# A change to a kernel

A Trainium2 kernel in raw Bass. Each change is traced through the code before it is run; then its result is given, and at the end why.

## The reference

~~~python
import numpy as np
import jax
import jax.numpy as jnp
def _softmax(x, axis=-1):
    return jax.nn.softmax(x, axis=axis)
def _gelu(x):
    return jax.nn.gelu(x, approximate=True)
def _silu(x):
    return jax.nn.silu(x)
def _sigmoid(x):
    return jax.nn.sigmoid(x)
def _layernorm(x, axis=-1, eps=1e-05):
    m = jnp.mean(x, axis=axis, keepdims=True)
    v = jnp.var(x, axis=axis, keepdims=True)
    return (x - m) / jnp.sqrt(v + eps)
def _scatter_add(tgt, idx, src, axis=0):
    return tgt.at[idx].add(src)
def _segment_sum(src, seg, n):
    return jax.ops.segment_sum(src, seg, n)
kernel_name = 'mk_adj_preln_d1_adj_r2_539ac5'
def setup_inputs(seed: int=0):
    np.random.seed(seed)
    _w = jnp.asarray
    def _rec_inputs():
        import jax
        import jax.numpy as jnp
        _gk = jax.random.key(seed)
        x = -0.0002928 + 1 * jax.random.normal(jax.random.fold_in(_gk, 1), (4096, 256), jnp.float32)
        _a = jax.random.bernoulli(jax.random.fold_in(_gk, 2), 0.00390625, (4096, 4096))
        adj = _a.astype(jnp.int32)
        return (x, adj)
    x, adj = _rec_inputs()
    def _L0_gnn_setup():
        import jax, jax.numpy as jnp
        import numpy as np
        N = 4096
        IN_F = 256
        OUT_F = 256
        ALPHA = 0.2
        NEG_INF = -9000000000000000.0
        key = jax.random.key(seed)
        k1, k2, k3, k4, k5 = jax.random.split(key, 5)
        x = jax.random.normal(k1, (N, IN_F), dtype=jnp.float32)
        adj = jax.random.randint(k2, (N, N), 0, 2, dtype=jnp.int32)
        W = jax.random.normal(k3, (OUT_F, IN_F), dtype=jnp.float32) / np.sqrt(IN_F)
        a1 = jax.random.normal(k4, (OUT_F,), dtype=jnp.float32) / np.sqrt(2 * OUT_F)
        a2 = jax.random.normal(k5, (OUT_F,), dtype=jnp.float32) / np.sqrt(2 * OUT_F)
        return {'x': x, 'adj': adj, 'W': W, 'a1': a1, 'a2': a2}
    _L0_gnn_all = _L0_gnn_setup()
    _L0_gnn_in = {k: v for k, v in _L0_gnn_all.items() if k in ('W', 'a1', 'a2')}
    del _L0_gnn_all
    return {'x': x, 'adj': adj, 'L0_gnn_W': _L0_gnn_in['W'], 'L0_gnn_a1': _L0_gnn_in['a1'], 'L0_gnn_a2': _L0_gnn_in['a2']}
def reference(x, adj, L0_gnn_W, L0_gnn_a1, L0_gnn_a2):
    import jax
    import jax.numpy as jnp
    def _L0_gnn_ref(x, adj, W, a1, a2):
        import jax, jax.numpy as jnp
        import numpy as np
        N = 4096
        IN_F = 256
        OUT_F = 256
        ALPHA = 0.2
        NEG_INF = -9000000000000000.0
        h = x @ W.T
        src = h @ a1
        dst = h @ a2
        e = jax.nn.leaky_relu(src[:, None] + dst[None, :], negative_slope=ALPHA)
        e = jnp.where(adj == 0, jnp.float32(NEG_INF), e)
        attention = jax.nn.softmax(e, axis=1)
        h_prime = attention @ h
        return h_prime
    h = jnp.maximum(_layernorm(x, axis=-1), 0.0)
    x = x + _L0_gnn_ref(h, adj, L0_gnn_W, L0_gnn_a1, L0_gnn_a2)
    return x
_drawn_inputs = setup_inputs
def setup_inputs(seed=0):
    import zlib
    import numpy as np
    out = dict(_drawn_inputs(seed))
    spreads = {}
    factors = {'L0_gnn_a1': 4.192}
    for name, (base, spread) in spreads.items():
        noise = np.random.default_rng([zlib.crc32(name.encode()), seed]).standard_normal(out[name].shape)
        drawn = base * np.exp(spread * noise) if base else spread * noise
        out[name] = jnp.asarray(drawn.astype(out[name].dtype))
    for name, factor in factors.items():
        out[name] = (out[name] * factor).astype(out[name].dtype)
    return out
~~~

## The kernel

This version passes the check below. Lines that stand in the diff are not repeated here, as marked.

~~~python
# ... lines 1 to 10 stand in the diff
    FW = F + 2
    FD = F + 1
    EPS = 1e-5
    W_PARTS = (slice(0, F), slice(F, FW))
    RB = 8
    NG = T // RB
    WG = RB * P
    HALF = RB // 2
    U = 8
    Q = T // U
    R = 4
    AHEAD = 2
    XB = 4
    CT = 512 // P
    CW = CT * P
    HN_UP = 2.0 ** 11
    W_UP = 2.0 ** 15
    P_UP = 2.0 ** 15
    H_DOWN = 2.0 ** -15
    ONE_UP = 2.0 ** 14
    H_UP = HN_UP * W_UP * H_DOWN
    ctx = ExitStack()
    with ctx:
        def sb(name, shape, dt=fp32):
            return ctx.enter_context(nc.sbuf_tensor(name, shape, dt))
        def sem(name):
            return ctx.enter_context(nc.semaphore(name))
        x_sb = sb("x_sb", [P, T, F])
        h_sb = sb("h_sb", [P, T, FW])
        v_sb = sb("v_sb", [P, T, 2, F + 2], fp16)
        c_row = sb("c_row", [P, N])
        adj_sb = sb("adj_sb", [P, R, WG], u32)
        p_sb = sb("p_sb", [P, R, WG])
        p_hi = sb("p_hi", [P, R, WG], fp16)
        p_lo = sb("p_lo", [P, R, WG], fp16)
        rows_sb = sb("rows_sb", [P, RB, FD])
        ident = sb("ident", [P, P])
        ones = sb("ones", [P, P])
        w_nat = sb("w_nat", [P, KC, F])
        w_f = sb("w_f", [P, KC, FW])
        w_hi = sb("w_hi", [P, KC, FW], fp16)
        w_lo = sb("w_lo", [P, KC, FW], fp16)
        a_sb = sb("a_sb", [P, KC, 2])
        squares = sb("squares", [P, KC, F])
        squares_a = sb("squares_a", [P, KC, 2])
        sumsq = sb("sumsq", [P, 2])
        norms = sb("norms", [P, 2])
        inv_norms = sb("inv_norms", [P, 2])
# ... lines 59 to 65 stand in the diff
        moments = sb("moments", [P, T, 2])
        eps_sb = sb("eps_sb", [P, 1])
        std = sb("std", [P, T])
        rstd = sb("rstd", [P, T])
        shift = sb("shift", [P, T])
        hn_sb = sb("hn_sb", [P, R, F])
        hnt_hi = sb("hnt_hi", [P, R, F], fp16)
        hnt_lo = sb("hnt_lo", [P, R, F], fp16)
        d_part = sb("d_part", [P, 1])
# ... lines 75 to 91 stand in the diff
        wa_done = sem("wa_done")
        sumsq_ready = sem("sumsq_ready")
        sumsq_summed = sem("sumsq_summed")
        wa_kept = sem("wa_kept")
        norms_ready = sem("norms_ready")
        w_scale_ready = sem("w_scale_ready")
# ... lines 98 to 111 stand in the diff
        h_done = sem("h_done")
        h_kept = sem("h_kept")
        d_part_ready = sem("d_part_ready")
        d_turned = sem("d_turned")
        d_one_ready = sem("d_one_ready")
        d_spread = sem("d_spread")
        exp_bias_ready = sem("exp_bias_ready")
# ... lines 119 to 128 stand in the diff
        v_ones_ready = sem("v_ones_ready")
        weights_ready = sem("weights_ready")
        p_hi_ready = sem("p_hi_ready")
        p_lo_ready = sem("p_lo_ready")
        slot_free = sem("slot_free")
        rows_done = sem("rows_done")
        rows_kept = sem("rows_kept")
        den_ready = sem("den_ready")
        inv_den_ready = sem("inv_den_ready")
        out_ready = sem("out_ready")
        last_stored = sem("last_stored")
        rows_free = sem("rows_free")
        c_all_turned = sem("c_all_turned")
        c_turned_kept = sem("c_turned_kept")
        c_flat_stored = sem("c_flat_stored")
        c_row_loaded = sem("c_row_loaded")
        out_stored = [sem(f"out_stored{k}") for k in range(RB)]
        x_v = x.rearrange("(t p) f -> p t f", p=P)
        w_v = w.rearrange("(c p) k -> p c k", p=P)
        w_tv = w_t.rearrange("(c p) o -> p c o", p=P)
        out_v = out.rearrange("(t p) f -> p t f", p=P)
        edges = adj_t.bitcast(u32)
# ... lines 151 to 163 stand in the diff
                sp.dma_start(adj_sb[:, u % R, :], edges[bass.ds(t * P, P), bass.ds(g * WG, WG)])\
                  .then_inc(adj_loaded[u % R], 16)
            def load_tiles(g, q, first):
                for u in range(U):
                    if u >= R or not first:
                        sp.wait_ge(weights_ready, g * T + q * U + (u - R + 1))
                    load_edges(u, q * U + u, g)
            load_tiles(0, 0, True)
            sp.wait_ge(c_turned_kept, 1)
            sp.dma_start(c_flat, c_turned[:]).then_inc(c_flat_stored, 16)
            sp.wait_ge(c_flat_stored, 16)
            sp.dma_start(c_row[:, WG:N], c_flat.rearrange("t p -> (t p)")[WG:N].partition_broadcast(P))\
              .then_inc(c_row_loaded, 16)
            with sp.Fori(1, Q) as q:
                load_tiles(0, q, False)
            with sp.Fori(1, NG) as g:
                with sp.Fori(0, Q) as q:
                    load_tiles(g, q, False)
            for k in range(RB):
                sp.wait_ge(out_ready, (NG - 1) * RB + k + 1)
                sp.dma_start(out_v[:, (NG - 1) * RB + k, :], rows_sb[:, k, 0:F]).then_inc(last_stored, 16)
            sp.wait_ge(last_stored, 16 * RB)
        @block.gpsimd
        def _(pool):
            nc.gpsimd.memset(ones[:], 1.0).then_inc(consts_ready, 1)
            nc.gpsimd.memset(eps_sb[:], EPS / HN_UP ** 2).then_inc(consts_ready, 1)
            pool.wait_ge(consts_ready, 2)
            nc.gpsimd.affine_select(out=ident[:], in_=ones[:], compare_op=ALU.is_equal, fill=0.0,
# ... lines 192 to 197 stand in the diff
                nc.gpsimd.tensor_tensor(v_sb[:, bass.ds(t, 1), 1, 0:F], h_sb[:, bass.ds(t, 1), 0:F],
                                        v_sb[:, bass.ds(t, 1), 0, 0:F], ALU.subtract).then_inc(v_lo_odd_ready, 1)
            with pool.Fori(0, NG - 1) as g:
                for k in range(RB):
                    pool.wait_ge(out_ready, g * RB + (k + 1))
                    pool.dma_start(out_v[:, bass.ds(g * RB + k, 1), :], rows_sb[:, k:k + 1, 0:F])\
                        .then_inc(out_stored[k], 16)
                for k in range(RB):
                    pool.wait_ge(out_stored[k], g * 16 + 16)
                    pool.sem_inc(rows_free, 1)
        @block.scalar
        def _(act):
            def std_of(m):
                act.wait_ge(moments_ready, (m + 1) * XB)
                nc.scalar.activation(std[:, m * XB:(m + 1) * XB], moments[:, m * XB:(m + 1) * XB, 1], ACT.Sqrt,
                                     bias=eps_sb[:, 0:1], scale=HN_UP ** -2).then_inc(std_ready, 1)
            def keep_h(t):
                act.wait_ge(h_done, t + 1)
                nc.scalar.activation(h_sb[:, t, :], ps[:, bank_h + t % 2, 0:FW], ACT.Copy, scale=H_DOWN)\
                    .then_inc(h_kept, 1)
            def normalise_odd(t):
                act.wait_ge(shift_ready, t // XB + 1)
                if t >= R:
                    act.wait_ge(hn_turned, t - R + 1)
# ... lines 222 to 265 stand in the diff
                nc.scalar.activation(p_hi[:, u % R, :], p_sb[:, u % R, :], ACT.Copy, scale=p_scale[:, bass.ds(t, 1)])\
                    .then_inc(p_hi_ready, 1)
            def split_first_halves():
                for part, ready, done in ((slice(0, CW), half_weights_ready, half_hi_ready),
# ... lines 270 to 289 stand in the diff
                tiles_group0(q, False)
            with act.Fori(1, NG) as g:
                for u in range(U):
                    if u == AHEAD:
                        keep_rows(g - 1)
                    split_hi(u, u, g * T)
                with act.Fori(1, Q) as q:
                    for u in range(U):
                        split_hi(u, q * U + u, g * T + q * U)
        @block.vector
        def _(dve):
            steps = [0]
            def link(instruction):
                steps[0] += 1
                instruction.then_inc(dve_step, 1)
                dve.wait_ge(dve_step, steps[0])
            def stats_of(t):
                if t % XB == 0:
                    dve.wait_ge(x_loaded[t // XB], 16)
                nc.vector.bn_stats(stats[:, t, :], x_sb[:, t, :]).then_inc(stats_ready, 1)
            def gather(t):
                dve.wait_ge(stats_ready, t + 1)
                nc.vector.bn_aggr(moments[:, t, :], stats[:, t, :]).then_inc(moments_ready, 1)
            def rstd_of(m):
                dve.wait_ge(std_ready, m + 1)
                batch = slice(m * XB, (m + 1) * XB)
                nc.vector.reciprocal(rstd[:, batch], std[:, batch]).then_inc(rstd_ready, 1)
                dve.wait_ge(rstd_ready, m + 1)
                nc.vector.scalar_tensor_tensor(out=shift[:, batch], in0=moments[:, batch, 0], scalar=-1.0,
# ... lines 319 to 366 stand in the diff
                    split_hn_lo(t - 1)
# ... lines 368 to 379 stand in the diff
                part = slice(m * CW, (m + 1) * CW)
                dve.wait_ge(c_exp_ready, m + 1)
                link(nc.vector.tensor_scalar(c_row[:, part], c_row[:, part], 1.0, None, ALU.min))
# ... lines 383 to 397 stand in the diff
                                               scalar=g_col[:, bass.ds(t, 1)], in1=adj_sb[:, u % R, :],
                                               op0=ALU.max, op1=ALU.min).then_inc(weights_ready, 1)
            def split_lo(u, t, n):
                dve.wait_ge(p_hi_ready, n + (u + 1))
# ... lines 402 to 411 stand in the diff
                nc.vector.tensor_scalar(den[:, bass.ds(g * RB + a, HALF)], rows_sb[:, a:a + HALF, F], den_scale[:, 0:1],
                                        None, ALU.mult).then_inc(den_ready, 1)
                dve.wait_ge(den_ready, g * 2 + (half + 1))
                nc.vector.reciprocal(inv_den[:, bass.ds(g * RB + a, HALF)], den[:, bass.ds(g * RB + a, HALF)])\
                    .then_inc(inv_den_ready, 1)
                dve.wait_ge(inv_den_ready, g * 2 + (half + 1))
            def rows_out(g, k):
                b = g * RB + k
                nc.vector.scalar_tensor_tensor(out=rows_sb[:, k:k + 1, 0:F], in0=rows_sb[:, k:k + 1, 0:F],
                                               scalar=inv_den[:, bass.ds(b, 1)], in1=x_sb[:, bass.ds(b, 1), :],
                                               op0=ALU.mult, op1=ALU.add).then_inc(out_ready, 1)
            def tiles_group0(q, first):
# ... lines 424 to 430 stand in the diff
            def tiles(g, q, first):
                for u in range(U):
                    edge_weights(u, q * U + u, g * (32 * Q) + q * 32 + 16 * (u // R + 1), g)
                    if u > 0 or not first:
                        split_lo(u - 1, q * U + (u - 1), g * T + q * U)
                    if first and AHEAD < u <= AHEAD + RB // 2:
                        if (u - AHEAD - 1) % 2 == 0:
                            inverses(g - 1, (u - AHEAD - 1) // 2)
                        for k in range(2 * (u - AHEAD - 1), 2 * (u - AHEAD)):
                            rows_out(g - 1, k)
            tiles_group0(0, True)
            with dve.Fori(1, Q) as q:
                tiles_group0(q, False)
            split_lo(U - 1, T - 1, T - U)
            dve.wait_ge(c_row_loaded, 16)
            with dve.Fori(1, NG) as g:
                tiles(g, 0, True)
                with dve.Fori(1, Q) as q:
                    tiles(g, q, False)
                split_lo(U - 1, T - 1, g * T + (T - U))
            for k in range(RB):
                b = (NG - 1) * RB + k
                dve.wait_ge(rows_done, b + 1)
                link(nc.vector.tensor_scalar(den[:, b:b + 1], ps[:, k, F:FD], den_scale[:, 0:1], None, ALU.mult))
                link(nc.vector.reciprocal(inv_den[:, b:b + 1], den[:, b:b + 1]))
                if k == 0:
                    dve.wait_ge(rows_free, (NG - 1) * RB + RB)
                nc.vector.scalar_tensor_tensor(out=rows_sb[:, k, 0:F], in0=ps[:, k, 0:F], scalar=inv_den[:, b:b + 1],
                                               in1=x_sb[:, b, :], op0=ALU.mult, op1=ALU.add).then_inc(out_ready, 1)
# ... lines 460 to 480 stand in the diff
                pe.wait_ge(hnt_hi_ready, t + 1)
                if t >= 2:
                    pe.wait_ge(h_kept, t - 1)
                o = ps[:, bank_h + t % 2, 0:FW]
                for c in range(KC):
                    a = hnt_hi[:, t % R, c * P:(c + 1) * P]
                    nc.tensor.matmul(o, a, w_hi[:, c, :], start=(c == 0), stop=False)
                    nc.tensor.matmul(o, a, w_lo[:, c, :], start=False, stop=False)
                pe.wait_ge(hnt_lo_ready, t + 1)
                for c in range(KC):
                    last = nc.tensor.matmul(o, hnt_lo[:, t % R, c * P:(c + 1) * P], w_hi[:, c, :],
                                            start=False, stop=(c == KC - 1))
                last.then_inc(h_done, 1)
            def spread_s(t):
                o = ps[:, bank_s + t // CT, (t % CT) * P:(t % CT + 1) * P]
                for c in range(KC):
                    hi, lo = (part[:, t % R, c * P:(c + 1) * P] for part in (hnt_hi, hnt_lo))
                    nc.tensor.matmul(o, w1_hi[:, c, :], hi, start=(c == 0), stop=False)
                    nc.tensor.matmul(o, w1_lo[:, c, :], hi, start=False, stop=False)
                    last = nc.tensor.matmul(o, w1_hi[:, c, :], lo, start=False, stop=(c == KC - 1))
# ... lines 501 to 519 stand in the diff
                                        v_sb[:, bass.ds(t, 1), v, 0:width],
                                        start=start, stop=stop, skip_group_check=True)
            def sums(u, t, n, g, first):
                if first and g is None:
                    pe.wait_ge(half_hi_ready, 1)
                else:
# ... lines 526 to 532 stand in the diff
                    product(u, t, k, p_hi, 1, False, False)
                pe.wait_ge(p_lo_ready, n + (u + 1))
                for k in range(RB):
                    done = product(u, t, k, p_lo, 0, False, False)
                done.then_inc(slot_free, 1)
            def last_sums(t, n, g):
                pe.wait_ge(p_lo_ready, n + U)
                for k in range(RB):
                    for u in (U - 2, U - 1):
                        product(u, t + u, k, p_hi, 0, False, False)
                        product(u, t + u, k, p_hi, 1, False, False)
                        done = product(u, t + u, k, p_lo, 0, False, u == U - 1)
                    done.then_inc(rows_done, 1)
                pe.wait_ge(rows_done, (g + 1) * RB)
                pe.sem_inc(slot_free, 2)
            def values_ready(q, u):
                pe.wait_ge(v_lo_odd_ready if u % 2 else v_lo_even_ready, q * (U // 2) + (u // 2 + 1))
            def tiles(g, q, first, last):
                n = q * U if g is None else g * T + q * U
                for u in range(U - 2 if last else U):
                    if g is None:
                        values_ready(q, u)
                    sums(u, q * U + u, n, g, first and u == 0)
                if last:
                    if g is None:
                        values_ready(q, U - 2)
                        values_ready(q, U - 1)
                    last_sums(q * U, n, 0 if g is None else g)
            def group(g):
                tiles(g, 0, True, False)
# ... lines 563 to 569 stand in the diff
                group(g)
def kernel(x, adj, L0_gnn_W, L0_gnn_a1, L0_gnn_a2):
    import numpy as np
    import concourse.bacc as bacc
    from concourse.bass_utils import run_bass_kernel_spmd as run
    w = np.asarray(L0_gnn_W)
    arrays = {
        "x": np.ascontiguousarray(x),
        "adj_t": np.ascontiguousarray(np.asarray(adj).T),
        "w": np.ascontiguousarray(w),
        "w_t": np.ascontiguousarray(w.T),
        "a1": np.ascontiguousarray(L0_gnn_a1),
        "a2": np.ascontiguousarray(L0_gnn_a2),
    }
    nc = bacc.Bacc("TRN2", target_bir_lowering=False, num_devices=1)
    args = [nc.dram_tensor(name, a.shape, mybir.dt.from_np(a.dtype), kind="ExternalInput").ap()
            for name, a in arrays.items()]
    out = nc.dram_tensor("out", arrays["x"].shape, mybir.dt.float32, kind="ExternalOutput").ap()
    gat_layer(nc, *args, out)
    return run(nc, [arrays], core_ids=[0]).results[0]["out"]
~~~

## The check

Each version is built for the chip and then run in the instruction-level simulator with its race detector on. The run must end, and the outputs must be finite and agree with the reference within bounds. A version can fail by a data race, a semaphore race, a deadlock, NaN or inf, wrong values, a read of memory that it has not written, or a refusal by the build. The simulator fills memory that was never written with NaN and refuses most reads of bytes that still belong to an earlier tile.

## Change 1, to the kernel above

~~~diff
--- before.py
+++ after.py
@@ -1,10 +1,12 @@
 import concourse.bass as bass
 from concourse import mybir
 from contextlib import ExitStack
+import math
 def gat_layer(nc, x, adj_t, w, w_t, a1, a2, out):
     fp32, fp16, u32 = mybir.dt.float32, mybir.dt.float16, mybir.dt.uint32
     ALU, ACT, AX = mybir.AluOpType, mybir.ActivationFunctionType, mybir.AxisListType
     P = 128
+    BUSY_START, BUSY_SPLIT, BUSY_C = 6, 6, 8
     N, F = x.shape
     T = N // P
     KC = F // P
@@ -59,7 +61,7 @@
         w_scale = sb("w_scale", [P, 2])
         w1_hi = sb("w1_hi", [P, KC, P], fp16)
         w1_lo = sb("w1_lo", [P, KC, P], fp16)
-        exp_scale = sb("exp_scale", [P, 4])
+        exp_scale = sb("exp_scale", [P, 5])
         exp_bias = sb("exp_bias", [P, 2])
         den_scale = sb("den_scale", [P, 1])
         stats = sb("stats", [P, T, nc.vector.BN_STATS_DIM])
@@ -75,17 +77,20 @@
         d_one = sb("d_one", [1, 1])
         c_col = sb("c_col", [P, T])
         g_col = sb("g_col", [P, T])
-        b_col = sb("b_col", [P, T])
         p_scale = sb("p_scale", [P, T])
+        warm = sb("warm", [P, 1])
         den = sb("den", [P, T])
         inv_den = sb("inv_den", [P, T])
         c_turned = sb("c_turned", [T, P])
         c_flat = nc.dram_tensor("c_flat", [T, P], fp32, kind="Internal").ap()
         ps = ctx.enter_context(nc.psum_tensor("ps", [P, 8, 512], fp32))
         bank_w, bank_d, bank_s = 0, 1, 2
-        bank_t, bank_h = 4, 6
+        bank_h = 6
+        banks_t = (4, 5, 1, 0)
+        turned_c = slice(512 - P, 512)
         x_loaded = [sem(f"x_loaded{m}") for m in range(T // XB)]
-        w_loaded = sem("w_loaded")
+        w_nat_loaded = sem("w_nat_loaded")
+        w_t_loaded = sem("w_t_loaded")
         adj_loaded = [sem(f"adj_loaded{u}") for u in range(R)]
         consts_ready = sem("consts_ready")
         dve_step = sem("dve_step")
@@ -98,14 +103,16 @@
         w_hi_ready = sem("w_hi_ready")
         half_weights_ready = sem("half_weights_ready")
         half_hi_ready = sem("half_hi_ready")
-        w_split = sem("w_split")
+        w_lo_ready = sem("w_lo_ready")
+        w1_ready = sem("w1_ready")
         stats_ready = sem("stats_ready")
         moments_ready = sem("moments_ready")
         rstd_ready = sem("rstd_ready")
         std_ready = sem("std_ready")
         shift_ready = sem("shift_ready")
-        hn_even_ready = sem("hn_even_ready")
+        hn_first_ready = sem("hn_first_ready")
         hn_odd_ready = sem("hn_odd_ready")
+        hn_third_ready = sem("hn_third_ready")
         hn_turned = sem("hn_turned")
         hnt_hi_ready = sem("hnt_hi_ready")
         hnt_lo_ready = sem("hnt_lo_ready")
@@ -119,10 +126,9 @@
         g_ready = sem("g_ready")
         c_exp_ready = sem("c_exp_ready")
         c_col_exp_ready = sem("c_col_exp_ready")
-        b_exp_ready = sem("b_exp_ready")
         c_col_ready = sem("c_col_ready")
         s_spread = sem("s_spread")
-        b_ready = sem("b_ready")
+        p_scale_ready = sem("p_scale_ready")
         v_hi_ready = sem("v_hi_ready")
         v_lo_even_ready = sem("v_lo_even_ready")
         v_lo_odd_ready = sem("v_lo_odd_ready")
@@ -151,13 +157,12 @@
         block = ctx.enter_context(nc.Block())
         @block.sync
         def _(sp):
-            sp.dma_start(x_sb[:, 0:XB, :], x_v[:, 0:XB, :]).then_inc(x_loaded[0], 16)
-            sp.dma_start(w_nat[:], w_v).then_inc(w_loaded, 16)
-            sp.dma_start(w_f[:, :, 0:F], w_tv).then_inc(w_loaded, 16)
+            sp.dma_start(w_nat[:], w_v).then_inc(w_nat_loaded, 16)
             for n, a in enumerate((a1, a2)):
                 sp.dma_start(a_sb[:, :, n], a.rearrange("(c p) -> p c", p=P),
-                             allow_slow_non_contiguous=True).then_inc(w_loaded, 16)
-            for m in range(1, T // XB):
+                             allow_slow_non_contiguous=True).then_inc(w_nat_loaded, 16)
+            sp.dma_start(w_f[:, :, 0:F], w_tv).then_inc(w_t_loaded, 16)
+            for m in range(T // XB):
                 sp.dma_start(x_sb[:, m * XB:(m + 1) * XB, :], x_v[:, m * XB:(m + 1) * XB, :])\
                   .then_inc(x_loaded[m], 16)
             def load_edges(u, t, g):
@@ -192,6 +197,19 @@
                                     base=0, pattern=[[-1, P]], channel_multiplier=1).then_inc(consts_ready, 1)
             pool.sem_inc(rows_free, RB)
             nc.gpsimd.memset(v_sb[:, :, 0, F:FD], ONE_UP).then_inc(v_ones_ready, 1)
+            def normalise_third(t):
+                pool.wait_ge(shift_ready, t // XB + 1)
+                if t >= R:
+                    pool.wait_ge(hn_turned, t - R + 1)
+                nc.gpsimd.tensor_scalar(hn_sb[:, t % R, :], x_sb[:, t, :], moments[:, t, 0:1], rstd[:, t:t + 1],
+                                        ALU.subtract, ALU.mult).then_inc(hn_third_ready, 1)
+            normalise_third(2)
+            pool.wait_ge(w_hi_ready, 2)
+            nc.gpsimd.tensor_copy(w1_hi[:], w_hi[:, :, F:F + 1].to_broadcast([P, KC, P])).then_inc(w1_ready, 1)
+            pool.wait_ge(w_lo_ready, 2)
+            nc.gpsimd.tensor_copy(w1_lo[:], w_lo[:, :, F:F + 1].to_broadcast([P, KC, P])).then_inc(w1_ready, 1)
+            for t in range(6, T, XB):
+                normalise_third(t)
             with pool.Fori(0, T // 2) as i:
                 t = i * 2 + 1
                 pool.wait_ge(v_hi_ready, i * 2 + 2)
@@ -222,44 +240,53 @@
                 nc.scalar.activation(hn_sb[:, t % R, :], x_sb[:, t, :], ACT.Identity, bias=shift[:, t:t + 1],
                                      scale=rstd[:, t:t + 1]).then_inc(hn_odd_ready, 1)
             act.wait_ge(consts_ready, 2)
-            std_of(0)
-            act.wait_ge(w_loaded, 64)
+            nc.scalar.activation(warm[:], eps_sb[:], ACT.Sqrt)
+            act.wait_ge(w_t_loaded, 16)
             nc.scalar.activation(squares[:], w_f[:, :, 0:F], ACT.Square, accum_out=sumsq[:, 0:1]).then_inc(sumsq_ready, 1)
+            act.wait_ge(wa_done, 1)
+            wa = ps[:, bank_w, 0:2 * KC].rearrange("p (c n) -> p c n", c=KC)
+            nc.scalar.activation(squares_a[:], wa, ACT.Square, accum_out=sumsq[:, 1:2]).then_inc(sumsq_ready, 1)
+            nc.scalar.activation(w_f[:, :, F:FW], wa, ACT.Copy).then_inc(wa_kept, 1)
+            act.wait_ge(sumsq_summed, 1)
+            nc.scalar.activation(norms[:], ps[:, bank_d, 0:2], ACT.Sqrt).then_inc(norms_ready, 1)
             act.wait_ge(wa_kept, 1)
-            nc.scalar.activation(squares_a[:], w_f[:, :, F:FW], ACT.Square, accum_out=sumsq[:, 1:2]).then_inc(sumsq_ready, 1)
-            act.wait_ge(sumsq_summed, 1)
-            nc.scalar.activation(norms[:], ps[:, bank_w, 8:10], ACT.Sqrt).then_inc(norms_ready, 1)
-            normalise_odd(1)
             act.wait_ge(w_scale_ready, 1)
             for n, part in enumerate(W_PARTS):
                 nc.scalar.activation(w_hi[:, :, part], w_f[:, :, part], ACT.Copy, scale=w_scale[:, n:n + 1]).then_inc(w_hi_ready, 1)
-            std_of(1)
+            std_of(0)
+            normalise_odd(1)
             for t in range(T):
                 act.wait_ge(hn_turned, t + 1)
                 if t >= R:
                     act.wait_ge(h_done, t - R + 1)
-                nc.scalar.activation(hnt_hi[:, t % R, :], ps[:, bank_t + t % 2, 0:F], ACT.Relu).then_inc(hnt_hi_ready, 1)
+                nc.scalar.activation(hnt_hi[:, t % R, :], ps[:, banks_t[t % R], 0:F], ACT.Relu).then_inc(hnt_hi_ready, 1)
                 if t % 2 == 0 and t + 3 < T:
                     normalise_odd(t + 3)
                 if t >= 1:
                     keep_h(t - 1)
+                if t == 0:
+                    std_of(1)
                 if t % XB == XB - 1 and t // XB + 2 < T // XB:
                     std_of(t // XB + 2)
             keep_h(T - 1)
+            def values_hi(t):
+                nc.scalar.activation(v_sb[:, bass.ds(t, 1), 0, 0:F], h_sb[:, bass.ds(t, 1), 0:F], ACT.Copy)\
+                    .then_inc(v_hi_ready, 1)
+            act.wait_ge(h_kept, T)
+            values_hi(0)
             act.wait_ge(exp_bias_ready, 1)
             for m in range(WG // CW):
                 act.wait_ge(s_spread, (m + 1) * CT)
                 nc.scalar.activation(c_row[:, m * CW:(m + 1) * CW], ps[:, bank_s + m, :], ACT.Exp,
-                                     bias=exp_bias[:, 0:1], scale=exp_scale[:, 3:4]).then_inc(c_exp_ready, 1)
+                                     bias=exp_bias[:, 0:1], scale=exp_scale[:, 4:5]).then_inc(c_exp_ready, 1)
                 if m == 0:
                     nc.scalar.activation(g_col[:], h_sb[:, :, F + 1], ACT.Exp, bias=exp_bias[:, 0:1],
                                          scale=exp_scale[:, 1:2]).then_inc(g_ready, 1)
-                    nc.scalar.activation(b_col[:], h_sb[:, :, F + 1], ACT.Exp, bias=exp_bias[:, 1:2],
-                                         scale=exp_scale[:, 2:3]).then_inc(b_exp_ready, 1)
+                    nc.scalar.activation(p_scale[:], h_sb[:, :, F + 1], ACT.Exp, bias=exp_bias[:, 1:2],
+                                         scale=exp_scale[:, 2:3]).then_inc(p_scale_ready, 1)
             nc.scalar.activation(c_col[:], h_sb[:, :, F], ACT.Exp, bias=exp_bias[:, 0:1],
                                  scale=exp_scale[:, 0:1]).then_inc(c_col_exp_ready, 1)
-            act.wait_ge(c_all_turned, 1)
-            nc.scalar.activation(c_turned[:], ps[0:T, bank_w, 0:P], ACT.Copy).then_inc(c_turned_kept, 1)
+            act.wait_ge(p_scale_ready, 1)
             def split_hi(u, t, n):
                 act.wait_ge(weights_ready, n + (u + 1))
                 act.wait_ge(slot_free, n + (u + 1))
@@ -270,20 +297,20 @@
                                           (slice(CW, WG), weights_ready, p_hi_ready)):
                     act.wait_ge(ready, 1)
                     nc.scalar.activation(p_hi[:, 0, part], p_sb[:, 0, part], ACT.Copy, scale=p_scale[:, 0:1]).then_inc(done, 1)
+                act.wait_ge(c_all_turned, 1)
+                nc.scalar.activation(c_turned[:], ps[0:T, RB - 1, turned_c], ACT.Copy).then_inc(c_turned_kept, 1)
             def keep_rows(g):
                 for k in range(RB):
                     act.wait_ge(rows_free, g * RB + (k + 1))
                     act.wait_ge(rows_done, g * RB + (k + 1))
                     nc.scalar.activation(rows_sb[:, k, :], ps[:, k, 0:FD], ACT.Copy).then_inc(rows_kept, 1)
-            act.wait_ge(b_ready, 1)
             def tiles_group0(q, first):
                 for u in range(U):
                     t = q * U + u
-                    nc.scalar.activation(v_sb[:, bass.ds(t, 1), 0, 0:F], h_sb[:, bass.ds(t, 1), 0:F], ACT.Copy)\
-                        .then_inc(v_hi_ready, 1)
                     if first and u == 0:
                         split_first_halves()
                     else:
+                        values_hi(t)
                         split_hi(u, t, q * U)
             tiles_group0(0, True)
             with act.Fori(1, Q) as q:
@@ -319,48 +346,48 @@
                                                in1=rstd[:, batch], op0=ALU.mult, op1=ALU.mult).then_inc(shift_ready, 1)
             def split_hn_lo(t):
                 dve.wait_ge(hnt_hi_ready, t + 1)
-                nc.vector.scalar_tensor_tensor(out=hnt_lo[:, t % R, :], in0=ps[:, bank_t + t % 2, 0:F], scalar=0.0,
+                nc.vector.scalar_tensor_tensor(out=hnt_lo[:, t % R, :], in0=ps[:, banks_t[t % R], 0:F], scalar=0.0,
                                                in1=hnt_hi[:, t % R, :], op0=ALU.max, op1=ALU.subtract)\
                     .then_inc(hnt_lo_ready, 1)
-            def normalise_even(t):
+            def normalise_first(t):
                 if t >= R:
                     dve.wait_ge(hn_turned, t - R + 1)
                 nc.vector.tensor_scalar(hn_sb[:, t % R, :], x_sb[:, t, :], moments[:, t, 0:1], rstd[:, t:t + 1],
-                                        ALU.subtract, ALU.mult).then_inc(hn_even_ready, 1)
+                                        ALU.subtract, ALU.mult).then_inc(hn_first_ready, 1)
             def moments_of_batch(m):
                 for t in range(m * XB, (m + 1) * XB):
                     stats_of(t)
                     if t > m * XB:
                         gather(t - 1)
                 gather(t)
-            moments_of_batch(0)
-            dve.wait_ge(w_loaded, 64)
-            dve.wait_ge(wa_done, 1)
-            nc.vector.tensor_copy(w_f[:, :, F:FW], ps[:, bank_w, 0:2 * KC].rearrange("p (c n) -> p c n", c=KC))\
-                .then_inc(wa_kept, 1)
-            rstd_of(0)
-            normalise_even(0)
-            normalise_even(2)
+            stats_of(0)
+            stats_of(1)
+            gather(0)
+            gather(1)
             dve.wait_ge(norms_ready, 1)
             link(nc.vector.tensor_scalar(norms[:], norms[:], 1e-15, None, ALU.max))
             link(nc.vector.reciprocal(inv_norms[:], norms[:]))
             nc.vector.tensor_scalar(w_scale[:], inv_norms[:], W_UP, None, ALU.mult).then_inc(w_scale_ready, 1)
-            for n, factor in enumerate((-0.8, 0.8, 0.2, -0.8 * H_DOWN)):
-                nc.vector.tensor_scalar(exp_scale[:, n:n + 1], norms[:, 1:2], factor / H_UP, None, ALU.mult)
-            link(nc.vector.tensor_scalar(den_scale[:], inv_norms[:, 0:1], H_UP / ONE_UP, None, ALU.mult))
+            stats_of(2)
+            stats_of(3)
+            gather(2)
+            gather(3)
+            dve.wait_ge(w_scale_ready, 1)
             for n, part in enumerate(W_PARTS):
                 dve.wait_ge(w_hi_ready, n + 1)
-                last = nc.vector.scalar_tensor_tensor(out=w_lo[:, :, part], in0=w_f[:, :, part], scalar=w_scale[:, n:n + 1],
-                                                      in1=w_hi[:, :, part], op0=ALU.mult, op1=ALU.subtract)
+                nc.vector.scalar_tensor_tensor(out=w_lo[:, :, part], in0=w_f[:, :, part], scalar=w_scale[:, n:n + 1],
+                                               in1=w_hi[:, :, part], op0=ALU.mult, op1=ALU.subtract).then_inc(w_lo_ready, 1)
+            rstd_of(0)
+            normalise_first(0)
+            for n, factor in enumerate((-0.8, 0.8, 0.2, -0.2, -0.8 * H_DOWN)):
+                last = nc.vector.tensor_scalar(exp_scale[:, n:n + 1], norms[:, 1:2], factor / H_UP, None, ALU.mult)
             link(last)
-            nc.vector.tensor_copy(w1_hi[:], w_hi[:, :, F:F + 1].to_broadcast([P, KC, P]))
-            nc.vector.tensor_copy(w1_lo[:], w_lo[:, :, F:F + 1].to_broadcast([P, KC, P])).then_inc(w_split, 1)
+            link(nc.vector.tensor_scalar(den_scale[:], inv_norms[:, 0:1], H_UP / ONE_UP, None, ALU.mult))
             moments_of_batch(1)
             for t in range(T):
-                if t % XB == XB - 2 and t + 2 < T:
+                if t % XB == 1 and t + 3 < T:
                     rstd_of(t // XB + 1)
-                if t % 2 == 0 and 2 <= t < T - 2:
-                    normalise_even(t + 2)
+                    normalise_first(t + 3)
                 if t + 2 * XB < T:
                     stats_of(t + 2 * XB)
                 if t >= 1:
@@ -368,12 +395,17 @@
                 if t + 2 * XB < T:
                     gather(t + 2 * XB)
             split_hn_lo(T - 1)
+            def values_lo_even(t):
+                dve.wait_ge(v_hi_ready, t + 1)
+                nc.vector.tensor_tensor(v_sb[:, bass.ds(t, 1), 1, 0:F], h_sb[:, bass.ds(t, 1), 0:F],
+                                        v_sb[:, bass.ds(t, 1), 0, 0:F], ALU.subtract).then_inc(v_lo_even_ready, 1)
             dve.wait_ge(h_kept, T)
             nc.vector.tensor_reduce(d_part[:], h_sb[:, :, F + 1], AX.X, ALU.max).then_inc(d_part_ready, 1)
             dve.wait_ge(d_turned, 1)
             nc.vector.tensor_reduce(d_one[:], ps[0:1, bank_d, 0:P], AX.X, ALU.max).then_inc(d_one_ready, 1)
+            values_lo_even(0)
             dve.wait_ge(d_spread, 1)
-            nc.vector.tensor_scalar(exp_bias[:, 1:2], exp_scale[:, 2:3], ps[:, bank_d, P:P + 1], -1.0, ALU.mult, ALU.mult)
+            nc.vector.tensor_scalar(exp_bias[:, 1:2], exp_scale[:, 3:4], ps[:, bank_d, P:P + 1], math.log(P_UP), ALU.mult, ALU.add)
             nc.vector.tensor_scalar(exp_bias[:, 0:1], exp_scale[:, 0:1], ps[:, bank_d, P:P + 1], None, ALU.mult)\
                 .then_inc(exp_bias_ready, 1)
             for m in range(WG // CW):
@@ -383,15 +415,13 @@
                 if m == 0:
                     dve.wait_ge(g_ready, 1)
                     dve.wait_ge(adj_loaded[0], 16)
+                if m == 1:
+                    dve.wait_ge(c_col_exp_ready, 1)
+                    nc.vector.tensor_scalar(c_col[:], c_col[:], 1.0, None, ALU.min).then_inc(c_col_ready, 1)
                 nc.vector.scalar_tensor_tensor(out=p_sb[:, 0, part], in0=c_row[:, part], scalar=g_col[:, 0:1],
                                                in1=adj_sb[:, 0, part], op0=ALU.max, op1=ALU.min)\
                     .then_inc(weights_ready if m else half_weights_ready, 1)
-                if m == 0:
-                    dve.wait_ge(b_exp_ready, 1)
-                    nc.vector.tensor_scalar(p_scale[:], b_col[:], P_UP, None, ALU.mult).then_inc(b_ready, 1)
-            dve.wait_ge(b_ready, 1)
-            dve.wait_ge(c_col_exp_ready, 1)
-            nc.vector.tensor_scalar(c_col[:], c_col[:], 1.0, None, ALU.min).then_inc(c_col_ready, 1)
+            dve.wait_ge(p_scale_ready, 1)
             def edge_weights(u, t, loads, g):
                 dve.wait_ge(adj_loaded[u % R], loads)
                 nc.vector.scalar_tensor_tensor(out=p_sb[:, u % R, :], in0=c_row[:, bass.ds(g * WG, WG)],
@@ -402,10 +432,6 @@
                 nc.vector.scalar_tensor_tensor(out=p_lo[:, u % R, :], in0=p_sb[:, u % R, :], scalar=p_scale[:, bass.ds(t, 1)],
                                                in1=p_hi[:, u % R, :], op0=ALU.mult, op1=ALU.subtract)\
                     .then_inc(p_lo_ready, 1)
-            def values_lo_even(t):
-                dve.wait_ge(v_hi_ready, t + 1)
-                nc.vector.tensor_tensor(v_sb[:, bass.ds(t, 1), 1, 0:F], h_sb[:, bass.ds(t, 1), 0:F],
-                                        v_sb[:, bass.ds(t, 1), 0, 0:F], ALU.subtract).then_inc(v_lo_even_ready, 1)
             def inverses(g, half):
                 a = half * HALF
                 dve.wait_ge(rows_kept, g * RB + (a + HALF))
@@ -424,7 +450,7 @@
                 for u in range(U):
                     if u > 0 or not first:
                         edge_weights(u, q * U + u, q * 32 + 16 * (u // R + 1), 0)
-                    if u % 2 == 0:
+                    if u % 2 == 0 and (u > 0 or not first):
                         values_lo_even(q * U + u)
                     if u > 0 or not first:
                         split_lo(u - 1, q * U + (u - 1), q * U)
@@ -460,21 +486,29 @@
         @block.tensor
         def _(pe):
             pe.sem_inc(slot_free, R)
-            pe.wait_ge(w_loaded, 64)
+            def keep_busy(bank, count):
+                for _ in range(count):
+                    nc.tensor.matmul(ps[:, bank, 0:P], ones[:], ones[:], start=True, stop=True)
+            pe.wait_ge(consts_ready, 1)
+            keep_busy(banks_t[0], BUSY_START)
+            pe.wait_ge(w_nat_loaded, 48)
             for c in range(KC):
                 for o in range(KC):
                     last = nc.tensor.matmul(ps[:, bank_w, 2 * c:2 * c + 2], w_nat[:, o, c * P:(c + 1) * P], a_sb[:, o, :],
                                             start=(o == 0), stop=(o == KC - 1))
             last.then_inc(wa_done, 1)
-            pe.wait_ge(consts_ready, 1)
             pe.wait_ge(sumsq_ready, 2)
-            nc.tensor.matmul(ps[:, bank_w, 8:10], ones[:], sumsq[:], start=True, stop=True).then_inc(sumsq_summed, 1)
+            nc.tensor.matmul(ps[:, bank_d, 0:2], ones[:], sumsq[:], start=True, stop=True).then_inc(sumsq_summed, 1)
+            keep_busy(banks_t[1], BUSY_SPLIT)
             def turn(t):
-                pe.wait_ge(hn_odd_ready if t % 2 else hn_even_ready, t // 2 + 1)
-                if t >= 2:
-                    pe.wait_ge(hnt_lo_ready, t - 1)
+                if t % 2:
+                    pe.wait_ge(hn_odd_ready, t // 2 + 1)
+                else:
+                    pe.wait_ge(hn_third_ready if t % XB else hn_first_ready, t // XB + 1)
+                if t >= R:
+                    pe.wait_ge(hnt_lo_ready, t - R + 1)
                 for c in range(KC):
-                    last = nc.tensor.transpose(ps[:, bank_t + t % 2, c * P:(c + 1) * P],
+                    last = nc.tensor.transpose(ps[:, banks_t[t % R], c * P:(c + 1) * P],
                                                hn_sb[:, t % R, c * P:(c + 1) * P], ident[:])
                 last.then_inc(hn_turned, 1)
             def project(t):
@@ -501,19 +535,22 @@
                 last.then_inc(s_spread, 1)
             pe.wait_ge(consts_ready, 3)
             turn(0)
-            pe.wait_ge(w_split, 1)
+            turn(1)
+            pe.wait_ge(w_lo_ready, 2)
             for t in range(T):
-                if t + 1 < T:
-                    turn(t + 1)
+                if t + 2 < T:
+                    turn(t + 2)
                 project(t)
+                if t == 0:
+                    pe.wait_ge(w1_ready, 2)
                 if t < RB:
                     spread_s(t)
             pe.wait_ge(d_part_ready, 1)
             nc.tensor.transpose(ps[0:1, bank_d, 0:P], d_part[:], ident[:]).then_inc(d_turned, 1)
+            keep_busy(banks_t[0], 1)
             pe.wait_ge(d_one_ready, 1)
             nc.tensor.matmul(ps[:, bank_d, P:P + 1], ones[0:1, :], d_one[:], start=True, stop=True).then_inc(d_spread, 1)
-            pe.wait_ge(c_col_ready, 1)
-            nc.tensor.transpose(ps[0:T, bank_w, 0:P], c_col[:], ident[:]).then_inc(c_all_turned, 1)
+            keep_busy(banks_t[1], BUSY_C)
             def product(u, t, k, part, v, start, stop):
                 width = F if v else FD
                 return nc.tensor.matmul(ps[:, k, 0:width], part[:, u % R, k * P:(k + 1) * P],
@@ -526,7 +563,11 @@
                     pe.wait_ge(p_hi_ready, n + (u + 1))
                 for k in range(RB):
                     if first and g is None and k == CT:
+                        pe.wait_ge(c_col_ready, 1)
+                        nc.tensor.transpose(ps[0:T, RB - 1, turned_c], c_col[:], ident[:]).then_inc(c_all_turned, 1)
                         pe.wait_ge(p_hi_ready, 1)
+                    if first and g is None and k == RB - 1:
+                        pe.wait_ge(c_turned_kept, 1)
                     if first and g is not None:
                         pe.wait_ge(rows_kept, (g - 1) * RB + (k + 1))
                     product(u, t, k, p_hi, 0, first, False)
@@ -563,7 +604,6 @@
                 with pe.Fori(1, Q - 1) as q:
                     tiles(g, q, False, False)
                 tiles(g, Q - 1, False, True)
-            pe.wait_ge(c_turned_kept, 1)
             pe.wait_ge(v_ones_ready, 1)
             group(None)
             with pe.Fori(1, NG) as g:
~~~

### Trace

1. Diff walk. Constants: `BUSY_*`, `math`; with N=4096 and F=256, T=32, KC=2, RB=8, WG=1024, U=8, Q=4, R=4, CT=4. Buffers: `exp_scale` grows to 5 columns, `b_col` goes, `warm` arrives; `banks_t = (4, 5, 1, 0)`, `turned_c` = columns 384:512. Semaphores: `w_loaded` and `w_split` are divided, `hn_even_ready` becomes first/third, `b_*` becomes `p_scale_ready`. SP: load order. Pool: `normalise_third` and the w1 copies. ACT: takes the wa copy, `values_hi(0)`, `p_scale` and the moved `c_turned`. DVE: reordered prologue, `normalise_first`, c_col inside m==1. PE: `keep_busy`, turn two tiles ahead, c_col transpose inside `sums`.

2. Weight loads. Three DMAs (w_nat, a1, a2) increment `w_nat_loaded`, and PE waits the full 48. One DMA increments `w_t_loaded`, and ACT waits 16. DVE reads `w_f` for `w_lo` without either wait, but only after `w_hi_ready`, which ACT raises after its own `w_t_loaded` wait and, for columns F:FW, after `wa_kept`. Every new byte has a writer ordered before it.

3. Norm chain. PE writes bank 0 columns 0:4 (`wa_done`). ACT squares them (`sumsq_ready` 2), then copies them to `w_f` (`wa_kept`). PE sums into bank 1 columns 0:2; ACT takes the root; DVE clamps, inverts and raises `w_scale_ready`. While ACT may still read bank 0, PE writes banks 1 and 5 only. While ACT reads bank 1 for norms, PE writes bank 5. The Trainium skill's collision rule is per bank and quadrant, so these pairs are apart. `norms` in place on DVE follows `norms_ready`.

4. Do banks 1 and 0, now also transpose banks, get overwritten early? turn(2) and turn(3) are issued after `pe.wait_ge(w_lo_ready, 2)`. That follows `w_hi_ready` 2, which ACT issues after `sumsq_summed`, the norms root and `wa_kept`. Both old readers are finished, so the reuse is safe.

5. Turn counts. first: t=0,4,..., wait t//4+1; third: t=2,6,..., wait t//4+1; odd: t//2+1. Tile 6 waits `hn_third_ready` 2, and Pool's second third is t=6. Tile 28 waits first 8; DVE issues first(0), then first(t+3) for t=1,5,...,25, eight in all. Tile 30 waits third 8: t=2 plus 6..30 is eight.

6. Transpose bank reuse. turn(4) writes bank 4 and waits `hnt_lo_ready` 1; split_hn_lo(0) is the last reader of tile 0 and itself follows `hnt_hi_ready` 1. turn(31) writes bank 0 after `hnt_lo_ready` 28, tile 27. The four-bank rotation matches the wait t-R+1.

7. Deadlock over the prologue. ACT: std_of(0) needs moments 4, gathered on DVE before `w_lo`; DVE reaches rstd_of(0) after `w_lo`, needing only `w_hi`. Pool's third(2) needs shift 1, then `w_hi` and `w_lo`, which are already done. PE t=0: turn(2), project(0), then `w1_ready` 2 from Pool: no cycle. ACT t=0: hnt_hi(0), normalise_odd(3), std_of(1) needing moments 8, which `moments_of_batch(1)` gives before the DVE loop.

8. Middle trip. DVE t=5 needs `std_ready` 3, from ACT t=3 after keep_h(2), so project(2). PE issues turn(4) first in t=2: first(4) came at DVE t=1, lo 1 also at t=1. project(2) needs lo(2), done at DVE t=3 before gather(11); std_of(2) needs moments 12, exactly that gather. turn(5) at PE t=3 needs odd(5), issued at ACT t=2 with shift 2 from DVE t=1. The chain only points backwards. Last: rstd_of(7) at DVE t=25 needs std_of(7) at ACT t=23, which waits moments 32, gathered at DVE t=23. It closes.

9. Is `hnt_hi` overwritten under spread_s? spread_s(0) follows `h_done` 1, so that wait alone does not cover it. hnt_hi(4) also waits `hn_turned` 5; turn(4) is issued at PE t=2, after spread_s(0). The Trainium skill states that matmuls start and complete in program order on TensorE, so turn(4)'s increment implies the spread finished. hnt_lo(4) follows hnt_hi(4). Safe.

10. `hn_sb` slots: each of the three writers waits `hn_turned` t-R+1. Pool's reads of x, moments and rstd hang on `shift_ready`, which follows DVE's `rstd_ready`, and that follows ACT's wait on moments. Pool touches SBUF only. Its two-op `tensor_scalar` with [P,1] fp32 scalars is not ruled out by anything the skill states, though elementwise work there is slow.

11. keep_busy. Bank 4 before turn(0), bank 5 before turn(1): same PE queue, no reader yet. `ones` is covered by `consts_ready` 1, since its memset is the first Pool increment. After the loop, banks 4 and 5 last served tiles 28 and 29, whose lo reads PE awaited in project. DVE meanwhile reads bank 1. Results are never read, and product's start overwrites.

12. Exponent values. `exp_scale` 3 is -0.2 and 4 is the old -0.8*H_DOWN, and ACT uses 4:5. `exp_bias` 1 = -0.2·s·dmax + ln 2^15, so `p_scale` equals old b_col times P_UP up to rounding. p_hi and p_lo share it, and numerator and denominator share p. At most about 32768, within fp16. ACT waits `p_scale_ready` itself before use; DVE waits it before split_lo.

13. v tiles. values_hi(0) runs after `h_kept` 32; the first u=0 now skips it, so `v_hi_ready` still counts t+1. values_lo_even(0) moves likewise and the loop skips it. PE's wait for even u is q*4+u//2+1: 1, 2, ..., 16. Matches.

14. c path. PE u=0: k=0..3 after `half_hi_ready`. Banks 2 and 3 were read by ACT's Exp m=0,1, issued before that split on the strict-FIFO ACT queue; PE's wait is on the later instruction. Bank 1's `exp_bias` reads precede `half_weights_ready` on DVE. At k=4 PE waits `c_col_ready`; DVE gives it in m=1 after `c_col_exp_ready`, an ACT instruction ahead of the splits. PE transposes to bank 7, then waits `p_hi_ready` 1, which ACT raises before it waits `c_all_turned`. No cycle.

15. Bank 7 collision? keep_h(31) read bank 7; PE passed `d_part_ready`, behind `h_kept` 32. ACT's c_turned read overlaps products to banks 4, 5 and 6 only; `k == RB - 1` waits `c_turned_kept` before writing bank 7. The removed wait before `group(None)` is thereby replaced. SP's wait follows load_tiles(0, 0), which needs `weights_ready` up to 4. DVE's fourth tile is u=3, and split_lo(2) before tile 4 does not gate it; slots begin free by `sem_inc(slot_free, R)`.

16. Does that chain hold PE at k=7 for ever? ACT does the c_turned copy directly after the second half split, before values_hi(1), so it waits only on the transpose already issued. It ends.

17. Weighing. SBUF shrinks slightly; all removed names have printed replacements. No count, bank or value fault emerged. The riskiest access is the c_col transpose into bank 7 beside ACT's read, closed by `pe.wait_ge(c_turned_kept, 1)` at k = RB-1. The remaining doubt is Pool's `tensor_scalar` form and detector details on same-engine order. The forecast is a pass.

Verdict before the run: it passes the check (chance of passing: 86 in 100).

### Result

The version passed the check.

## Why change 1 passed

A near version failed with a data race:

~~~text
PsumBankConflict: PSUM bank conflict (core 0): PE WRITE(ps) and the earlier Activation READ(ps) both use PSUM bank 0, partitions 0-31, and nothing orders them: the earlier instruction is Activation instruction #4 and engine PE is only synchronized with Activation instructions through #3.
Prior Instruction I-489 : ACT Activation out=[dt.float32@w_f_set+256:[[516, 128], [258, 2], [1, 2]]] in=[dt.float32@ps_set:[[4096, 128], [1, 4]], 0, 1, 0] func=ActivationFunctionType.Copy  update:S[wa_kept]++1
[cut]
~~~

From that version to this one:

~~~diff
--- before.py
+++ after.py
@@ -249,5 +249,5 @@
             nc.scalar.activation(w_f[:, :, F:FW], wa, ACT.Copy).then_inc(wa_kept, 1)
             act.wait_ge(sumsq_summed, 1)
-            nc.scalar.activation(norms[:], ps[:, bank_w, 8:10], ACT.Sqrt).then_inc(norms_ready, 1)
+            nc.scalar.activation(norms[:], ps[:, bank_d, 0:2], ACT.Sqrt).then_inc(norms_ready, 1)
             act.wait_ge(wa_kept, 1)
             act.wait_ge(w_scale_ready, 1)
@@ -499,5 +499,5 @@
             last.then_inc(wa_done, 1)
             pe.wait_ge(sumsq_ready, 2)
-            nc.tensor.matmul(ps[:, bank_w, 8:10], ones[:], sumsq[:], start=True, stop=True).then_inc(sumsq_summed, 1)
+            nc.tensor.matmul(ps[:, bank_d, 0:2], ones[:], sumsq[:], start=True, stop=True).then_inc(sumsq_summed, 1)
             keep_busy(banks_t[1], BUSY_SPLIT)
             def turn(t):
~~~

The easiest place to break was bank 0 while the projected vectors leave it. ACT reads `wa` from `bank_w` twice: the Square with `accum_out=sumsq[:, 1:2]`, which raises `sumsq_ready` to 2, then the Copy into `w_f[:, :, F:FW]`, which raises `wa_kept`. PE waits only `sumsq_ready` 2 before the ones-by-`sumsq` matmul, so the Copy may still be reading.

In the near version that matmul wrote `ps[:, bank_w, 8:10]`, the same bank at other columns. The message names the pair: a PE write against ACT instruction #4, I-489, the Copy with `wa_kept`, PE being synchronized only through #3. Here the matmul writes `ps[:, bank_d, 0:2]`, so no order with the Copy is needed. The skill page on PSUM gives the rule: two engines must not touch one bank and quadrant at once, disjoint columns included.

Bank 0 is next written by turn(3), behind `pe.wait_ge(w_lo_ready, 2)`, which reaches back through `w_hi_ready` to ACT's `wa_kept` wait.

Before the change, `bank_w, 8:10` was safe: DVE made the copy, and ACT waited `wa_kept` before the second Square, so `sumsq_ready` 2 implied that the bank had been read.

The trace in hindsight. The forecast was right. Step 3 decided it: it put the Copy after the second `sumsq_ready` increment and noted that "PE writes banks 1 and 5 only" while ACT may still read bank 0, which is exactly the difference from the near version. Step 4 closed the later reuse of banks 0 and 1. Step 17 ranked the bank 7 transpose as riskiest; `c_all_turned` orders the transpose before ACT's read, and `c_turned_kept` orders that read before the product into bank 7. The pass settles, for the build and simulator, the doubts over Pool's two-op `tensor_scalar` and over same-engine order; a chip run was not run. No step rested on left-out lines.

To carry over. When a PSUM copy moves to another engine and now follows the increment that releases the next matmul, check whether that matmul's bank is still being read, whatever the columns.
